# A change to a kernel

A Trainium2 kernel in Tile. Each change is traced through the code before it is run; then its result is given, and at the end why.

## The inputs

From the reference program:

~~~python
kernel_name = 'mk_conv_preact_d2_conv_nchw384_25aa02'
def setup_inputs(seed: int = 0):
    np.random.seed(seed)
    _w = jnp.asarray
    def _rec_inputs():
        import jax
        import jax.numpy as jnp
        _gk = jax.random.key(seed)
        x = -0.0001538 + 1 * jax.random.normal(jax.random.fold_in(_gk, 1), (4, 384, 64, 64), jnp.float32)
        return x
    x = _rec_inputs()
    def _L0_conv_setup():
        import jax, jax.numpy as jnp
        import numpy as np
        DIM = 384
        D_STATE = 16
        D_CONV = 4
        EXPAND = 2
        D_INNER = EXPAND * DIM
        DT_RANK = DIM // 16
        B_SZ, H_SP, W_SP = (4, 64, 64)
        def _silu(v):
            return v * jax.nn.sigmoid(v)
        key = jax.random.key(seed)
        ks = jax.random.split(key, 12)
        s = lambda k, shape, scale: jax.random.normal(k, shape, dtype=jnp.float32) * scale
        x = jax.random.normal(ks[0], (B_SZ, DIM, H_SP, W_SP), dtype=jnp.float32)
        inputs = {'x': x, 'ln_w': jnp.ones((DIM,), jnp.float32), 'ln_b': jnp.zeros((DIM,), jnp.float32), 'in_proj_w': s(ks[1], (2 * D_INNER, DIM), DIM ** (-0.5)), 'conv_w': s(ks[2], (D_INNER, 1, D_CONV), D_CONV ** (-0.5)), 'conv_b': s(ks[3], (D_INNER,), 0.02), 'x_proj_w': s(ks[4], (DT_RANK + 2 * D_STATE, D_INNER), D_INNER ** (-0.5)), 'dt_w': s(ks[5], (D_INNER, DT_RANK), DT_RANK ** (-0.5)), 'dt_b': s(ks[6], (D_INNER,), 0.5) - 4.0, 'A_log': jnp.log(jnp.broadcast_to(jnp.arange(1, D_STATE + 1, dtype=jnp.float32), (D_INNER, D_STATE))), 'D': jnp.ones((D_INNER,), jnp.float32), 'out_proj_w': s(ks[7], (DIM, D_INNER), D_INNER ** (-0.5))}
        return inputs
    _L0_conv_all = _L0_conv_setup()
    _L0_conv_in = {k: v for k, v in _L0_conv_all.items() if k in ('ln_w', 'ln_b', 'in_proj_w', 'conv_w', 'conv_b', 'x_proj_w', 'dt_w', 'dt_b', 'A_log', 'D', 'out_proj_w', )}
    del _L0_conv_all
    def _L1_conv_setup():
        import jax, jax.numpy as jnp
        import numpy as np
        K, P, S, HEADS = (3, 1, 2, 12)
        key = jax.random.key(seed)
        ks = jax.random.split(key, 6)
        B, C, H, W = (8, 384, 64, 64)
        k4h = K ** 4 * HEADS
        return {'x': jax.random.normal(ks[0], (B, C, H, W), jnp.float32), 'attn_w': jax.random.normal(ks[1], (k4h, C), jnp.float32) * 0.02, 'attn_b': jnp.zeros((k4h,), jnp.float32), 'conv_w': jax.random.normal(ks[2], (K * K * C, C), jnp.float32) * np.sqrt(2.0 / (K * K * C)), 'proj_w': jax.random.normal(ks[3], (C, C), jnp.float32) * 0.02, 'proj_b': jnp.zeros((C,), jnp.float32)}
    _L1_conv_all = _L1_conv_setup()
    _L1_conv_in = {k: v for k, v in _L1_conv_all.items() if k in ('attn_w', 'attn_b', 'conv_w', 'proj_w', 'proj_b', )}
    del _L1_conv_all
    return {
        "x": x,
        "L0_conv_ln_w": _L0_conv_in["ln_w"],
        "L0_conv_ln_b": _L0_conv_in["ln_b"],
        "L0_conv_in_proj_w": _L0_conv_in["in_proj_w"],
        "L0_conv_conv_w": _L0_conv_in["conv_w"],
        "L0_conv_conv_b": _L0_conv_in["conv_b"],
        "L0_conv_x_proj_w": _L0_conv_in["x_proj_w"],
        "L0_conv_dt_w": _L0_conv_in["dt_w"],
        "L0_conv_dt_b": _L0_conv_in["dt_b"],
        "L0_conv_A_log": _L0_conv_in["A_log"],
        "L0_conv_D": _L0_conv_in["D"],
        "L0_conv_out_proj_w": _L0_conv_in["out_proj_w"],
        "L1_conv_attn_w": _L1_conv_in["attn_w"],
        "L1_conv_attn_b": _L1_conv_in["attn_b"],
        "L1_conv_conv_w": _L1_conv_in["conv_w"],
        "L1_conv_proj_w": _L1_conv_in["proj_w"],
        "L1_conv_proj_b": _L1_conv_in["proj_b"],
    }
~~~

## The kernel

This version passes the check below. Parts that the changes do not touch are left out, as marked.

~~~python
import concourse.bass as bass
import concourse.tile as tile
from concourse import mybir
from concourse._compat import with_exitstack
F32 = mybir.dt.float32
AF = mybir.ActivationFunctionType
ALU = mybir.AluOpType
AX = mybir.AxisListType
P = 128
C = 384
NCB = C // P
DI = 768
NJ = DI // P
NS = 16
RK = 24
KC = 4
TM = 241
CG = 32
NQ = DI // CG
NG = NS // 4
# ... lines 21 to 81 stand in the diff
    lnb = load("lnb", [P, NCB])
    win = load("win", [P, NCB, 2 * DI])
    cw = load("cw", [P, NJ, KC])
# ... lines 85 to 93 stand in the diff
    wout = load("wout", [P, NJ, NCB, P])
    cdiag = wp.tile([P, NJ, KC, P], F32, tag="cdiag", name="cdiag")
# ... lines 96 to 324 stand in the diff
    B, _, H, W = out.shape
    NR = 4
    NW = W // 2
    NT = H // (2 * NR)
    ROWS = 2 * NR + 1
    NA = HEADS * KK * KK
    NH = NA // 2
    scale = float(HD) ** -0.5
    _, ident, _, _ = consts
    wp = ctx.enter_context(tc.tile_pool(name="wp1", bufs=1))
    io = ctx.enter_context(tc.tile_pool(name="io1", bufs=2))
    act = ctx.enter_context(tc.tile_pool(name="act1", bufs=2))
    pa = ctx.enter_context(tc.tile_pool(name="pa", bufs=1, space=bass.MemoryType.PSUM))
    pv = ctx.enter_context(tc.tile_pool(name="pv", bufs=2, space=bass.MemoryType.PSUM))
    pt = ctx.enter_context(tc.tile_pool(name="pt", bufs=2, space=bass.MemoryType.PSUM))
    po = ctx.enter_context(tc.tile_pool(name="po", bufs=2, space=bass.MemoryType.PSUM))
    def load(name, shape):
        t = wp.tile(shape, F32, tag=name, name=name)
        nc.sync.dma_start(t, w[name])
        return t
    wa = load("wa", [P, NCB, NA])
    ab = load("ab", [1, NA])
    wv = load("wv", [P, NCB, KK, C])
    wpr = load("wpr", [P, NCB, NCB, P])
    pb = load("pb", [P, NCB])
    ones = wp.tile([1, P], F32, tag="ones", name="ones")
    nc.gpsimd.memset(ones, 1.0)
    nc.vector.tensor_scalar_mul(wa, wa, 0.25)
    carry = None
    for b in range(B):
        for t in range(NT):
            first, last = t == 0, t == NT - 1
            lo = 1 if first else 0
            xr = io.tile([P, NCB, ROWS, W], F32, tag="xr", name="xr")
            for cb in range(NCB):
                nc.sync.dma_start(
                    xr[:, cb, lo:, :],
                    x1[b, :, (2 * NR * t + lo - 1) * W : (2 * NR * t + ROWS - 1) * W].rearrange(
                        "(p cb) (r w) -> p cb r w", cb=NCB, w=W
                    )[:, cb],
                )
            xp = act.tile([P, 3, NCB, ROWS, NW], F32, tag="xp", name="xp")
            nc.gpsimd.memset(xp[:, 0, :, :, 0:1], 0.0)
            if first:
                nc.gpsimd.memset(xp[:, :, :, 0, :], 0.0)
            for kj in range(3):
                j0 = 1 if kj == 0 else 0
                w0 = 2 * j0 + kj - 1
                for odd in range(2):
                    r0 = 1 if odd else 2 * lo
                    i0 = NR + 1 if odd else lo
                    i1 = ROWS if odd else NR + 1
                    nc.scalar.activation(
                        xp[:, kj, :, i0:i1, j0:],
                        xr[:, :, r0:ROWS:2, w0 : W - 2 + kj : 2],
                        AF.Identity,
                        bias=bi1[:, b : b + 1],
                        scale=sc1[:, b : b + 1],
                    )
            xf = xp.rearrange("p kj cb r w -> p kj cb (r w)")
            def pixel(q):
                ki, kj = divmod(q, 3)
                row = (0, NR + 1, 1)[ki]
                return xf[:, kj, :, row * NW : (row + NR) * NW]
            t2 = act.tile([P, NCB, NR * NW], F32, tag="t2", name="t2")
            t3 = act.tile([P, NCB, NR * NW], F32, tag="t3", name="t3")
            nc.vector.tensor_add(t2, pixel(4), pixel(5))
            nc.vector.tensor_add(t3, pixel(7), pixel(8))
            nc.vector.tensor_add(t2, t2, t3)
            psa = pa.tile([P, 2, 512], F32, tag="psa", name="psa")
            for h in range(2):
                nc.tensor.matmul(
                    psa[:, h, :NH], ones, ab[:, h * NH : (h + 1) * NH], start=True, stop=False
                )
                for cb in range(NCB):
                    nc.tensor.matmul(
                        psa[:, h, :NH],
                        t2[:, cb, :],
                        wa[:, cb, h * NH : (h + 1) * NH],
                        start=False,
                        stop=(cb == NCB - 1),
                    )
            at = act.tile([P, 2, NH // KK, KK], F32, tag="at", name="at")
            mx = act.tile([P, 2, NH // KK], F32, tag="mx", name="mx")
            for h in range(2):
                logits = psa[:, h, :NH].rearrange("p (a q) -> p a q", q=KK)
                nc.vector.reduce_max(mx[:, h, :], logits, AX.X)
                nc.vector.tensor_sub(
                    at[:, h], logits, mx[:, h, :].unsqueeze(2).to_broadcast([P, NH // KK, KK])
                )
            nc.scalar.activation(at, at, AF.Exp, scale=scale)
            rs = act.tile([P, 2, NH // KK], F32, tag="rs", name="rs1")
            nc.vector.reduce_sum(rs, at, AX.X)
            nc.vector.reciprocal(rs, rs)
            nc.vector.tensor_mul(at, at, rs.unsqueeze(3).to_broadcast([P, 2, NH // KK, KK]))
            a4 = at.rearrange("p h a q -> p (h a q)").rearrange("p (n o q) -> p n o q", n=HEADS, q=KK)
            acc = act.tile([P, KK, C], F32, tag="acc", name="acc")
            for q in range(KK):
                pix = pixel(q)
                psv = pv.tile([P, C], F32, tag="psv", name="psv")
# ... lines 425 to 432 left out
                prod = acc if q == 0 else act.tile([P, KK, C], F32, tag="prod", name="prod", bufs=3)
                nc.vector.tensor_mul(
                    prod.rearrange("p o (n d) -> p n o d", d=HD),
                    a4[:, :, :, q : q + 1].to_broadcast([P, HEADS, KK, HD]),
                    psv.rearrange("p (n d) -> p n d", d=HD).unsqueeze(2).to_broadcast([P, HEADS, KK, HD]),
# ... lines 438 to 442 left out
            if first:
# ... lines 444 to 447 left out
            for o in range(KK):
                ki, kj = divmod(o, 3)
                pst = pt.tile([P, NCB, P], F32, tag="pst", name="pst")
                for cb in range(NCB):
                    nc.tensor.transpose(pst[:, cb, :], acc[:, o, cb * P : (cb + 1) * P], ident)
                dst = fold[:, :, ki : ki + 2 * NR - 1 : 2, kj : kj + W - 1 : 2]
                nc.vector.tensor_add(dst, dst, pst.rearrange("p cb (r w) -> p cb r w", w=NW))
            carry = fold
            ot = io.tile([P, NCB, ROWS, W], F32, tag="ot", name="ot")
            spans = [(lo, 2 * NR)] + ([(2 * NR, ROWS)] if last else [])
            for r0, r1 in spans:
                n = (r1 - r0) * W
                for cb in range(NCB):
                    pso = po.tile([P, 512], F32, tag="pso", name="pso")
                    for cc in range(NCB):
                        nc.tensor.matmul(
                            pso[:, :n],
                            wpr[:, cc, cb, :],
                            fold[:, cc, r0:r1, 1 : W + 1],
                            start=(cc == 0),
                            stop=(cc == NCB - 1),
                        )
                    nc.vector.scalar_tensor_tensor(
                        ot[:, cb, r0:r1, :],
                        pso[:, :n].rearrange("p (r w) -> p r w", w=W),
                        pb[:, cb : cb + 1],
                        xr[:, cb, r0:r1, :],
                        ALU.add,
                        ALU.add,
                    )
            hi = spans[-1][1]
            y0 = 2 * NR * t - 1
            for cb in range(NCB):
                nc.sync.dma_start(
                    out[b].rearrange("(p cb) h w -> p cb h w", cb=NCB)[:, cb, y0 + lo : y0 + hi, :],
                    ot[:, cb, lo:hi, :],
                )
@with_exitstack
def layers(ctx, tc, w, out):
    nc = tc.nc
    x = w["x"]
    B, _, H, W = x.shape
    dram = ctx.enter_context(tc.tile_pool(name="dram", bufs=1, space=bass.MemoryType.DRAM))
    cp = ctx.enter_context(tc.tile_pool(name="cp", bufs=1))
    x1 = dram.tile([B, C, H * W], F32, tag="x1", name="x1")
    blk12 = cp.tile([P, P], F32, tag="blk12", name="blk12")
    nc.sync.dma_start(blk12, w["blk12"])
    ident = cp.tile([P, P], F32, tag="ident", name="ident")
    nc.sync.dma_start(ident, w["ident"])
    eps = cp.tile([P, 1], F32, tag="eps", name="eps")
    nc.gpsimd.memset(eps, 1e-5)
    one = cp.tile([P, 1], F32, tag="one", name="one")
    nc.gpsimd.memset(one, 1.0)
    sc1 = cp.tile([P, B], F32, tag="sc1", name="sc1")
    bi1 = cp.tile([P, B], F32, tag="bi1", name="bi1")
    consts = (blk12, ident, eps, one)
    mamba_layer(tc, x.rearrange("b c h w -> b c (h w)"), w, x1, sc1, bi1, consts)
    outlook_layer(tc, x1, w, out, sc1, bi1, consts)
def layouts(inputs):
    import numpy as np
    g = {k: np.asarray(v) for k, v in inputs.items()}
    c = np.ascontiguousarray
    def inner(v):
        v = v.reshape(NJ, P, *v.shape[1:])
        return c(np.swapaxes(v, 0, 1))
    a = {}
    a["x"] = c(g["x"])
    a["lnw"] = c(g["L0_conv_ln_w"].reshape(P, NCB))
    a["lnb"] = c(g["L0_conv_ln_b"].reshape(P, NCB))
    a["win"] = c(g["L0_conv_in_proj_w"].T.reshape(P, NCB, 2 * DI))
    a["cw"] = inner(g["L0_conv_conv_w"].reshape(DI, KC))
    a["cbias"] = inner(g["L0_conv_conv_b"])
    wx = g["L0_conv_x_proj_w"]
    a["wx"] = inner(np.concatenate([wx[RK:], wx[:RK]], 0).T)
    a["wdt"] = c(g["L0_conv_dt_w"].T)
    a["dtb"] = inner(g["L0_conv_dt_b"])
    a["alog"] = c(
        g["L0_conv_A_log"].reshape(NQ, CG, NG, 4).transpose(3, 1, 0, 2).reshape(P, NQ, NG)
    )
    a["dvec"] = inner(g["L0_conv_D"])
    a["wout"] = c(inner(g["L0_conv_out_proj_w"].T).reshape(P, NJ, P, NCB).transpose(0, 1, 3, 2))
    a["wa"] = c(g["L1_conv_attn_w"].T.reshape(P, NCB, -1))
    a["ab"] = c(g["L1_conv_attn_b"].reshape(1, -1))
    a["wv"] = c(g["L1_conv_conv_w"].reshape(KK, C, C).transpose(2, 0, 1).reshape(P, NCB, KK, C))
    wpr = g["L1_conv_proj_w"].T.reshape(NCB, P, P, NCB)
    a["wpr"] = c(wpr.transpose(1, 0, 3, 2))
    a["pb"] = c(g["L1_conv_proj_b"].reshape(P, NCB))
    f = np.float32
    a["ident"] = np.eye(P, dtype=f)
    a["avg"] = np.full((P, P), 1.0 / C, f)
# ... lines 538 to 546 stand in the diff
    import concourse.bacc as bacc
    from concourse.bass_utils import run_bass_kernel_spmd
    arrays = {f"in_{k}": v for k, v in layouts(inputs).items()}
    nc = bacc.Bacc("TRN2", target_bir_lowering=False, num_devices=1)
    w = {
        k[3:]: nc.dram_tensor(k, v.shape, F32, kind="ExternalInput").ap() for k, v in arrays.items()
    }
    out = nc.dram_tensor("out", arrays["in_x"].shape, F32, kind="ExternalOutput").ap()
    with tile.TileContext(nc) as tc:
        layers(tc, w, out)
    r = run_bass_kernel_spmd(nc, [arrays], core_ids=[0])
    return r.results[0]["out"]
~~~

## The check

Each version is built for the chip and then run in the instruction-level simulator with its race detector on. The run must end, and the outputs must be finite and agree with the reference within bounds. A version can fail by a data race, a semaphore race, a deadlock, NaN or inf, wrong values, a read of memory that it has not written, or a refusal by the build. The simulator fills memory that was never written with NaN and refuses most reads of bytes that still belong to an earlier tile. Tile gives a tile its slot at its first write; tiles of one tag take their slots in the order in which the code first writes them, while other ready work may be reordered; a deadlock over slots is found when the kernel is built. The race detector takes semaphore waits and drains, with what follows from them, as order. Queue order serves between TensorE's matmuls and transposes, except in the row-tile case below; on another engine it does not order a compute instruction's write after an earlier compute instruction's read, whatever the distance. It also counts as data races, when nothing orders them, two engines on one PSUM bank and 32-partition quadrant, reads included; two matmuls from different row tiles of one tiling mode into one bank and quadrant; and two Pool instructions in which different Q7 cores both read or both write the same 16 partitions, the cores being counted from each operand's start partition. A wait on an engine's compute instruction covers its earlier compute instructions. Most reads of SBUF or PSUM bytes last written under another tensor's name are refused, padding included.

## Change 1, to the kernel above

~~~diff
--- before.py
+++ after.py
@@ -21,61 +21,82 @@
 HEADS = 12
 HD = C // HEADS
 KK = 9
-def group_norm_coeffs(nc, small, psum, blk12, eps, mv, sc, bi):
+class InOrder:
+    def __init__(self, tc, engine):
+        self.tc = tc
+        self.engine = engine
+    def __getattr__(self, name):
+        issue = getattr(self.engine, name)
+        def call(*args, **kwargs):
+            return self.tc.keep_in_program_order(issue(*args, **kwargs))
+        return call
+def group_norm_coeffs(pe, ve, gp, small, psum, blk12, mhalf, mv, sc, bi):
     pm = psum.tile([P, 2, TM], F32, tag="mm", name="pm")
     for cb in range(NCB):
-        nc.tensor.matmul(pm[:, 0, 0:1], blk12, mv[:, cb, 0:1], start=(cb == 0), stop=(cb == NCB - 1))
+        pe.matmul(pm[:, 0, 0:1], blk12, mv[:, cb, 0:1], start=(cb == 0), stop=(cb == NCB - 1))
     mg = small.tile([P, 1], F32, tag="mg", name="mg")
-    nc.vector.tensor_copy(mg, pm[:, 0, 0:1])
+    ve.tensor_copy(mg, pm[:, 0, 0:1])
     dev = small.tile([P, NCB], F32, tag="dev", name="dev")
-    nc.vector.tensor_scalar(dev, mv[:, :, 0], mg, None, ALU.subtract)
-    nc.vector.tensor_mul(dev, dev, dev)
-    nc.vector.tensor_add(dev, dev, mv[:, :, 1])
+    ve.tensor_scalar(dev, mv[:, :, 0], mg, None, ALU.subtract)
+    ve.tensor_mul(dev, dev, dev)
+    ve.tensor_add(dev, dev, mv[:, :, 1])
     pv = psum.tile([P, 2, TM], F32, tag="mm", name="pv")
     for cb in range(NCB):
-        nc.tensor.matmul(pv[:, 0, 0:1], blk12, dev[:, cb : cb + 1], start=(cb == 0), stop=(cb == NCB - 1))
-    sd = small.tile([P, 1], F32, tag="sd", name="sd")
-    nc.scalar.activation(sd, pv[:, 0, 0:1], AF.Sqrt, bias=eps)
-    nc.vector.reciprocal(sc, sd)
-    nc.vector.scalar_tensor_tensor(bi, mg, -1.0, sc, ALU.mult, ALU.mult)
+        pe.matmul(pv[:, 0, 0:1], blk12, dev[:, cb : cb + 1], start=(cb == 0), stop=(cb == NCB - 1))
+    ve.tensor_scalar_add(sc, pv[:, 0, 0:1], 1e-5)
+    gp.tensor_tensor(sc, sc, mhalf, ALU.pow)
+    ve.scalar_tensor_tensor(bi, mg, -1.0, sc, ALU.mult, ALU.mult)
 @with_exitstack
 def mamba_layer(ctx, tc, x, w, x1, sc1, bi1, consts):
     nc = tc.nc
     B, _, L = x.shape
     blk12, ident, eps, one = consts
+    pe, ve, ae, gp, sp = (
+        InOrder(tc, e) for e in (nc.tensor, nc.vector, nc.scalar, nc.gpsimd, nc.sync)
+    )
     wp = ctx.enter_context(tc.tile_pool(name="wp", bufs=1))
     small = ctx.enter_context(tc.tile_pool(name="small", bufs=2))
-    io = ctx.enter_context(tc.tile_pool(name="io", bufs=4))
+    io = ctx.enter_context(tc.tile_pool(name="io", bufs=3))
     front = ctx.enter_context(tc.tile_pool(name="front", bufs=1))
     cross = ctx.enter_context(tc.tile_pool(name="cross", bufs=2))
     rep = ctx.enter_context(tc.tile_pool(name="rep", bufs=3))
     scan = ctx.enter_context(tc.tile_pool(name="scan", bufs=5))
     dram = ctx.enter_context(tc.tile_pool(name="dscr", bufs=3, space=bass.MemoryType.DRAM))
     pmm = ctx.enter_context(tc.tile_pool(name="pmm", bufs=2, space=bass.MemoryType.PSUM))
-    prx = ctx.enter_context(tc.tile_pool(name="prx", bufs=1, space=bass.MemoryType.PSUM))
+    pbb = ctx.enter_context(tc.tile_pool(name="pbb", bufs=1, space=bass.MemoryType.PSUM))
     pda = ctx.enter_context(tc.tile_pool(name="pda", bufs=1, space=bass.MemoryType.PSUM))
     py = ctx.enter_context(tc.tile_pool(name="py", bufs=1, space=bass.MemoryType.PSUM))
-    def load(name, shape, engine=nc.sync):
+    def load(name, shape):
         t = wp.tile(shape, F32, tag=name, name=name)
-        engine.dma_start(t, w[name])
+        sp.dma_start(t, w[name])
         return t
+    mhalf = wp.tile([P, 1], F32, tag="mhalf", name="mhalf")
+    gp.memset(mhalf, -0.5)
+    XT = 256
+    NX = L // XT
     coeffs = {}
-    XT = 256
-    def x_stats(b):
-        st = small.tile([P, NCB, L // XT, 6], F32, tag="xst", name="xst", bufs=1)
-        for i in range(L // XT):
-            xs = io.tile([P, NCB, XT], F32, tag="xt", name="xs")
-            nc.sync.dma_start(xs, x[b, :, i * XT : (i + 1) * XT].rearrange("(p cb) l -> p cb l", cb=NCB))
-            for cb in range(NCB):
-                nc.vector.bn_stats(st[:, cb, i, :], xs[:, cb, :])
+    xstats = {}
+    def x_load(b, i):
+        if i == 0:
+            xstats[b] = small.tile([P, NCB, NX, 6], F32, tag="xst", name="xst", bufs=1)
+        xs = io.tile([P, NCB, XT], F32, tag="xt", name="xs")
+        sp.dma_start(xs, x[b, :, i * XT : (i + 1) * XT].rearrange("(p cb) l -> p cb l", cb=NCB))
+        return xs
+    def x_stat(b, i, xs):
+        st = xstats[b]
+        for cb in range(NCB):
+            ve.bn_stats(st[:, cb, i, :], xs[:, cb, :])
+    def x_coeffs(b):
         mv = small.tile([P, NCB, 2], F32, tag="mv", name="mv")
         for cb in range(NCB):
-            nc.vector.bn_aggr(mv[:, cb, :], st[:, cb].rearrange("p a s -> p (a s)"))
+            ve.bn_aggr(mv[:, cb, :], xstats[b][:, cb].rearrange("p a s -> p (a s)"))
         sc = small.tile([P, 1], F32, tag="sc0", name="sc0")
         bi = small.tile([P, 1], F32, tag="bi0", name="bi0")
-        group_norm_coeffs(nc, small, pmm, blk12, eps, mv, sc, bi)
+        group_norm_coeffs(pe, ve, gp, small, pmm, blk12, mhalf, mv, sc, bi)
         coeffs[b] = (sc, bi)
-    x_stats(0)
+    for i in range(NX):
+        x_stat(0, i, x_load(0, i))
+    x_coeffs(0)
     avg = load("avg", [P, P])
     onesc = load("onesc", [P, 1])
     lnw = load("lnw", [P, NCB])
@@ -85,9 +106,8 @@
     cbias = load("cbias", [P, NJ])
     wx = load("wx", [P, NJ, 2 * NS + RK])
     wdt = wp.tile([2 * NS + RK, DI], F32, tag="wdt", name="wdt")
-    nc.sync.dma_start(wdt[2 * NS :, :], w["wdt"])
+    sp.dma_start(wdt[2 * NS :, :], w["wdt"])
     dtb = load("dtb", [P, NJ])
-    erep = load("erep", [P, 4, P])
     ssum = load("ssum", [P, CG])
     alog = load("alog", [P, NQ, NG])
     dvec = load("dvec", [P, NJ])
@@ -96,229 +116,370 @@
     ddiag = wp.tile([P, NJ, P], F32, tag="ddiag", name="ddiag")
     for j in range(NJ):
         for k in range(KC):
-            nc.gpsimd.tensor_scalar(cdiag[:, j, k, :], ident, cw[:, j, k : k + 1], None, ALU.mult)
-        nc.gpsimd.tensor_scalar(ddiag[:, j, :], ident, dvec[:, j : j + 1], None, ALU.mult)
+            gp.tensor_scalar(cdiag[:, j, k, :], ident, cw[:, j, k : k + 1], None, ALU.mult)
+        gp.tensor_scalar(ddiag[:, j, :], ident, dvec[:, j : j + 1], None, ALU.mult)
     aneg = wp.tile([P, NQ, NG], F32, tag="aneg", name="aneg")
-    nc.scalar.activation(aneg, alog, AF.Exp)
-    nc.vector.tensor_scalar_mul(aneg, aneg, -1.0)
-    mhalf = wp.tile([P, 1], F32, tag="mhalf", name="mhalf")
-    nc.gpsimd.memset(mhalf, -0.5)
+    ae.activation(aneg, alog, AF.Exp)
+    ve.tensor_scalar_mul(aneg, aneg, -1.0)
+    chunks = [(b, ci, t0, min(TM, L - t0)) for b in range(B) for ci, t0 in enumerate(range(0, L, TM))]
+    NC = -(-L // TM)
+    NU = NQ // 2
     halo = {}
-    def front_part(b, t0, t):
-        sc, bi = coeffs[b]
-        xt = io.tile([P, NCB, XT], F32, tag="xt", name="xt")
-        nc.sync.dma_start(xt[:, :, :t], x[b, :, t0 : t0 + t].rearrange("(p cb) l -> p cb l", cb=NCB))
-        u = front.tile([P, NCB, TM], F32, tag="u", name="u")
-        nc.scalar.activation(u[:, :, :t], xt[:, :, :t], AF.Identity, bias=bi, scale=sc)
-        ps = pmm.tile([P, 2, TM], F32, tag="mm", name="ps_ln")
+    class Chunk:
+        pass
+    live = {}
+    def f_load(c):
+        c.xt = io.tile([P, NCB, XT], F32, tag="xt", name="xt")
+        sp.dma_start(
+            c.xt[:, :, : c.t], x[c.b, :, c.t0 : c.t0 + c.t].rearrange("(p cb) l -> p cb l", cb=NCB)
+        )
+    def f_norm(c):
+        t = c.t
+        sc, bi = coeffs[c.b]
+        c.u = u = front.tile([P, NCB, TM], F32, tag="u", name="u", bufs=2)
+        ae.activation(u[:, :, :t], c.xt[:, :, :t], AF.Identity, bias=bi, scale=sc)
+        c.ps = pmm.tile([P, 2, TM], F32, tag="mm", name="ps_ln")
         for cb in range(NCB):
-            nc.tensor.matmul(ps[:, 0, :t], avg, u[:, cb, :t], start=(cb == 0), stop=(cb == NCB - 1))
-        nc.vector.tensor_sub(u[:, :, :t], u[:, :, :t], ps[:, 0:1, :t].to_broadcast([P, NCB, t]))
-        sq = front.tile([P, NCB, TM], F32, tag="sq", name="sq")
-        nc.scalar.activation(sq[:, :, :t], u[:, :, :t], AF.Square)
-        half = (t + 1) // 2
-        spans = [(0, half), (half, t - half)]
+            pe.matmul(c.ps[:, 0, :t], avg, u[:, cb, :t], start=(cb == 0), stop=(cb == NCB - 1))
+    def f_center(c):
+        t, u = c.t, c.u
+        ve.tensor_sub(u[:, :, :t], u[:, :, :t], c.ps[:, 0:1, :t].to_broadcast([P, NCB, t]))
+        c.sq = front.tile([P, NCB, TM], F32, tag="sq", name="sq")
+        ae.activation(c.sq[:, :, :t], u[:, :, :t], AF.Square)
+    def f_var(c):
+        half = (c.t + 1) // 2
+        c.spans = [(0, half), (half, c.t - half)]
         pv = pmm.tile([P, 2, TM], F32, tag="mm", name="ps_var")
-        vs = front.tile([P, 2], F32, tag="vs", name="vs")
-        for i, (k0, n) in enumerate(spans):
+        for i, (k0, n) in enumerate(c.spans):
             for cb in range(NCB):
-                nc.tensor.matmul(
-                    pv[:n, 0, i : i + 1], sq[:, cb, k0 : k0 + n], onesc, start=(cb == 0), stop=(cb == NCB - 1)
-                )
-            nc.vector.tensor_scalar_add(vs[:n, i : i + 1], pv[:n, 0, i : i + 1], 1e-5)
-            nc.gpsimd.tensor_tensor(vs[:n, i : i + 1], vs[:n, i : i + 1], mhalf[:n], ALU.pow)
-        pr = pmm.tile([P, 2, TM], F32, tag="mm", name="ps_rs")
-        for i, (k0, n) in enumerate(spans):
-            nc.tensor.matmul(
-                pr[:, 0, k0 : k0 + n],
-                vs[:n, i : i + 1].to_broadcast([n, P]),
+                pe.matmul(
+                    pv[:n, i, 0:1], c.sq[:, cb, k0 : k0 + n], onesc, start=(cb == 0), stop=(cb == NCB - 1)
+                )
+        c.vs = front.tile([P, 2], F32, tag="vs", name="vs")
+        for i, (k0, n) in enumerate(c.spans):
+            ve.tensor_scalar_add(c.vs[:n, i : i + 1], pv[:n, i, 0:1], 1e-5)
+    def f_root(c):
+        for i, (k0, n) in enumerate(c.spans):
+            gp.tensor_tensor(c.vs[:n, i : i + 1], c.vs[:n, i : i + 1], mhalf[:n], ALU.pow)
+        c.ps = pmm.tile([P, 2, TM], F32, tag="mm", name="ps_rs")
+        for i, (k0, n) in enumerate(c.spans):
+            pe.matmul(
+                c.ps[:, 0, k0 : k0 + n],
+                c.vs[:n, i : i + 1].to_broadcast([n, P]),
                 ident[:n, :n],
                 start=True,
                 stop=True,
             )
-        nc.vector.tensor_mul(u[:, :, :t], u[:, :, :t], pr[:, 0:1, :t].to_broadcast([P, NCB, t]))
+    def f_scale(c):
+        t, u = c.t, c.u
+        ve.tensor_mul(u[:, :, :t], u[:, :, :t], c.ps[:, 0:1, :t].to_broadcast([P, NCB, t]))
         for cb in range(NCB):
-            nc.scalar.activation(
+            ae.activation(
                 u[:, cb, :t], u[:, cb, :t], AF.Identity, bias=lnb[:, cb : cb + 1], scale=lnw[:, cb : cb + 1]
             )
-        def project(jj):
-            pp = pmm.tile([P, 2, TM], F32, tag="mm", name="ps_in")
-            for h in range(2):
-                for cb in range(NCB):
-                    nc.tensor.matmul(
-                        pp[:, h, :t],
-                        win[:, cb, (2 * jj + h) * P : (2 * jj + h + 1) * P],
-                        u[:, cb, :t],
-                        start=(cb == 0),
-                        stop=(cb == NCB - 1),
-                    )
-            return pp
-        xb = front.tile([P, NJ, KC - 1 + TM], F32, tag="xb", name="xb")
-        if t0 == 0:
-            nc.vector.memset(xb[:, :, 0 : KC - 1], 0.0)
-        else:
-            nc.scalar.copy(xb[:, :, 0 : KC - 1], halo[b])
-        for jj in range(NJ // 2):
-            pp = project(jj)
-            nc.scalar.copy(xb[:, 2 * jj : 2 * jj + 2, KC - 1 : KC - 1 + t], pp[:, :, :t])
-        if t0 + t < L:
-            halo[b] = small.tile([P, NJ, KC - 1], F32, tag="halo", name="halo")
-            nc.scalar.copy(halo[b], xb[:, :, t : t + KC - 1])
-        xc = cross.tile([P, NJ, TM], F32, tag="xc", name="xc")
-        for jj in range(NJ // 2):
-            pp = pmm.tile([P, 2, TM], F32, tag="mm", name="ps_cv")
-            for h in range(2):
-                j = 2 * jj + h
-                for k in range(KC):
-                    nc.tensor.matmul(
-                        pp[:, h, :t], cdiag[:, j, k, :], xb[:, j, k : k + t], start=(k == 0), stop=(k == KC - 1)
-                    )
-                nc.scalar.activation(xc[:, j, :t], pp[:, h, :t], AF.Identity, bias=cbias[:, j : j + 1])
-        zs = cross.tile([P, NJ, TM], F32, tag="zs", name="zs")
-        for jj in range(NJ // 2):
-            pp = project(NJ // 2 + jj)
-            nc.scalar.copy(zs[:, 2 * jj : 2 * jj + 2, :t], pp[:, :, :t])
-        nc.scalar.activation(xc[:, :, :t], xc[:, :, :t], AF.Silu)
-        nc.scalar.activation(zs[:, :, :t], zs[:, :, :t], AF.Silu)
+    def project(c, jj, dst):
+        t = c.t
+        pp = pmm.tile([P, 2, TM], F32, tag="mm", name="ps_in")
+        for h in range(2):
+            for cb in range(NCB):
+                pe.matmul(
+                    pp[:, h, :t],
+                    win[:, cb, (2 * jj + h) * P : (2 * jj + h + 1) * P],
+                    c.u[:, cb, :t],
+                    start=(cb == 0),
+                    stop=(cb == NCB - 1),
+                )
+        ae.copy(dst, pp[:, :, :t])
+    def f_x(c, jj):
+        t = c.t
+        if jj == 0:
+            c.xb = front.tile([P, NJ, KC - 1 + TM], F32, tag="xb", name="xb")
+            if c.t0 == 0:
+                ve.memset(c.xb[:, :, 0 : KC - 1], 0.0)
+            else:
+                ae.copy(c.xb[:, :, 0 : KC - 1], halo[c.b])
+        project(c, jj, c.xb[:, 2 * jj : 2 * jj + 2, KC - 1 : KC - 1 + t])
+        if jj == NJ // 2 - 1 and c.t0 + t < L:
+            halo[c.b] = small.tile([P, NJ, KC - 1], F32, tag="halo", name="halo")
+            ae.copy(halo[c.b], c.xb[:, :, t : t + KC - 1])
+    def f_conv(c, jj):
+        t = c.t
+        if jj == 0:
+            c.xc = cross.tile([P, NJ, TM], F32, tag="xc", name="xc", bufs=3)
+        pp = pmm.tile([P, 2, TM], F32, tag="mm", name="ps_cv")
+        for h in range(2):
+            j = 2 * jj + h
+            for k in range(KC):
+                pe.matmul(
+                    pp[:, h, :t], cdiag[:, j, k, :], c.xb[:, j, k : k + t], start=(k == 0), stop=(k == KC - 1)
+                )
+        for h in range(2):
+            j = 2 * jj + h
+            ae.activation(c.xc[:, j, :t], pp[:, h, :t], AF.Identity, bias=cbias[:, j : j + 1])
+    def f_z(c, jj):
+        if jj == 0:
+            c.zs = cross.tile([P, NJ, TM], F32, tag="zs", name="zs", bufs=3)
+        project(c, NJ // 2 + jj, c.zs[:, 2 * jj : 2 * jj + 2, : c.t])
+    def f_gates(c):
+        t = c.t
+        ae.activation(c.xc[:, :, :t], c.xc[:, :, :t], AF.Silu)
+        ae.activation(c.zs[:, :, :t], c.zs[:, :, :t], AF.Silu)
+    def f_bc(c):
+        t = c.t
         px = pmm.tile([P, 2, TM], F32, tag="mm", name="ps_xd")
         for j in range(NJ):
-            nc.tensor.matmul(
-                px[: 2 * NS + RK, 0, :t], wx[:, j, :], xc[:, j, :t], start=(j == 0), stop=(j == NJ - 1)
+            pe.matmul(
+                px[: 2 * NS + RK, 0, :t], wx[:, j, :], c.xc[:, j, :t], start=(j == 0), stop=(j == NJ - 1)
             )
-        xd = front.tile([2 * NS + RK, TM], F32, tag="xd", name="xd", bufs=2)
-        nc.scalar.copy(xd[:, :t], px[: 2 * NS + RK, 0, :t])
+        c.xd = front.tile([2 * NS + RK, TM], F32, tag="xd", name="xd")
+        ae.copy(c.xd[:, :t], px[: 2 * NS + RK, 0, :t])
         bcd = dram.tile([2, NG, 4, TM], F32, tag="bcd", name="bcd")
-        nc.sync.dma_start(bcd[:, :, :, :t].rearrange("k g r t -> (k g r) t"), xd[: 2 * NS, :t])
-        bc = []
-        for k in range(2):
-            m = cross.tile([P, NG, TM], F32, tag=f"bc{k}", name=f"bc{k}")
-            for r in range(4):
-                nc.sync.dma_start(
-                    m[CG * r : CG * (r + 1), :, :t], bcd[k, :, r, :t].unsqueeze(0).to_broadcast([CG, NG, t])
-                )
-            bc.append(m)
-        dt = front.tile([P, NJ, TM], F32, tag="dt", name="dt")
+        sp.dma_start(bcd[:, :, :, :t].rearrange("k g r t -> (k g r) t"), c.xd[: 2 * NS, :t])
+        c.bcd = bcd
+    def f_dt(c):
+        t = c.t
+        c.dt = front.tile([P, NJ, TM], F32, tag="dt", name="dt")
         for jj in range(NJ // 2):
             pp = pmm.tile([P, 2, TM], F32, tag="mm", name="ps_dt")
             for h in range(2):
                 j = 2 * jj + h
-                nc.tensor.matmul(
-                    pp[:, h, :t], wdt[2 * NS :, j * P : (j + 1) * P], xd[2 * NS :, :t], start=True, stop=True
-                )
-                nc.scalar.activation(dt[:, j, :t], pp[:, h, :t], AF.Identity, bias=dtb[:, j : j + 1])
-        nc.scalar.activation(dt[:, :, :t], dt[:, :, :t], AF.Softplus)
-        dtx = cross.tile([P, NJ, TM], F32, tag="dtx", name="dtx")
-        nc.vector.tensor_mul(dtx[:, :, :t], dt[:, :, :t], xc[:, :, :t])
-        dtd = dram.tile([NJ, P, TM], F32, tag="dtd", name="dtd")
-        nc.sync.dma_start(dtd[:, :, :t].rearrange("j p t -> p j t"), dt[:, :, :t])
-        dxd = dram.tile([NJ, P, TM], F32, tag="dxd", name="dxd")
-        nc.sync.dma_start(dxd[:, :, :t].rearrange("j p t -> p j t"), dtx[:, :, :t])
-        return xc, zs, dtx, bc, dtd, dxd
+                pe.matmul(
+                    pp[:, h, :t], wdt[2 * NS :, j * P : (j + 1) * P], c.xd[2 * NS :, :t], start=True, stop=True
+                )
+            for h in range(2):
+                j = 2 * jj + h
+                ae.activation(c.dt[:, j, :t], pp[:, h, :t], AF.Identity, bias=dtb[:, j : j + 1])
+        c.bc = []
+        for k in range(2):
+            m = cross.tile([P, NG, TM], F32, tag=f"bc{k}", name=f"bc{k}")
+            for r in range(4):
+                sp.dma_start(
+                    m[CG * r : CG * (r + 1), :, :t], c.bcd[k, :, r, :t].unsqueeze(0).to_broadcast([CG, NG, t])
+                )
+            c.bc.append(m)
+    def f_softplus(c):
+        t = c.t
+        ae.activation(c.dt[:, :, :t], c.dt[:, :, :t], AF.Exp)
+        ae.activation(c.dt[:, :, :t], c.dt[:, :, :t], AF.Ln, bias=1.0)
+        c.dtd = dram.tile([NJ, P, TM], F32, tag="dtd", name="dtd")
+        sp.dma_start(c.dtd[:, :, :t].rearrange("j p t -> p j t"), c.dt[:, :, :t])
+    def f_dtx(c):
+        t = c.t
+        dtx = front.tile([P, NJ, TM], F32, tag="dtx", name="dtx")
+        ve.tensor_mul(dtx[:, :, :t], c.dt[:, :, :t], c.xc[:, :, :t])
+        c.dxd = dram.tile([NJ, P, TM], F32, tag="dxd", name="dxd")
+        sp.dma_start(c.dxd[:, :, :t].rearrange("j p t -> p j t"), dtx[:, :, :t])
+    plan = {
+        0: [f_load],
+        1: [f_norm],
+        2: [f_center],
+        3: [f_var],
+        4: [f_root],
+        5: [f_scale],
+        6: [lambda c: f_x(c, 0)],
+        7: [lambda c: f_x(c, 1)],
+        8: [lambda c: f_x(c, 2)],
+        9: [lambda c: f_conv(c, 0)],
+        10: [lambda c: f_conv(c, 1)],
+        11: [lambda c: f_conv(c, 2)],
+        12: [lambda c: f_z(c, 0)],
+        13: [lambda c: f_z(c, 1)],
+        14: [lambda c: f_z(c, 2), f_gates],
+        15: [f_bc],
+        16: [f_dt],
+        17: [f_softplus, f_dtx],
+    }
+    def front_parts(s):
+        for k in (s // NU + 1, s // NU + 2):
+            if 0 <= k < len(chunks):
+                for part in plan.get(s - NU * (k - 2), []):
+                    if k not in live:
+                        c = live[k] = Chunk()
+                        c.b, c.ci, c.t0, c.t = chunks[k]
+                    part(live[k])
     das = [pda.tile([P, NG * (1 + TM)], F32, tag=f"da{i}", name=f"da{i}") for i in range(2)]
-    turn = [0, None]
+    zeroed = [None, None]
+    bp = pbb.tile([P, 2, TM], F32, tag="bp", name="bp")
+    ND = NG // 2
+    units = {}
     states = {}
-    def scan_part(b, t0, t, parts, st1, ci):
-        xc, zs, dtx, (bb, cc), dtd, dxd = parts
-        seg = 1 + t
-        if turn[1] != t:
-            for d in das:
-                nc.vector.memset(d[:, : NG * seg].rearrange("p (g s) -> p g s", s=seg)[:, :, 0:1], 0.0)
-            turn[1] = t
-        if t0 == 0:
-            states[b] = small.tile([P, NQ, NG], F32, tag="st", name="st")
-            nc.vector.memset(states[b], 0.0)
-        st = states[b]
-        xr = io.tile([P, NCB, XT], F32, tag="xr", name="xr", bufs=2)
-        nc.sync.dma_start(xr[:, :, :t], x[b, :, t0 : t0 + t].rearrange("(p cb) l -> p cb l", cb=NCB))
-        for j in range(NJ):
+    sums = {}
+    class Unit:
+        def __init__(self, n):
+            k, m = divmod(n, NU)
+            self.c = live[k]
+            self.t = self.c.t
+            self.seg = 1 + self.t
+            self.j, h = divmod(m, 2)
+            self.i0 = 2 * h
+            self.q0 = 4 * self.j + self.i0
+            self.first = h == 0
+    def unit(n):
+        if not 0 <= n < NU * len(chunks):
+            return None
+        if n not in units:
+            units[n] = Unit(n)
+        return units[n]
+    def s_fetch(n):
+        u, u2 = unit(n), unit(n + 1)
+        c, t = u.c, u.t
+        u.dtr = u2.dtr = rep.tile([P, 4, TM], F32, tag="dtr", name="dtr")
+        u.dxr = u2.dxr = rep.tile([P, 4, TM], F32, tag="dxr", name="dxr")
+        for m, d in ((u.dxr, c.dxd), (u.dtr, c.dtd)):
+            for r in range(4):
+                sp.dma_start(
+                    m[CG * r : CG * (r + 1), :, :t], d[u.j, :, :t].rearrange("(i c) t -> c i t", c=CG)
+                )
+    def s_inputs(u):
+        c, t = u.c, u.t
+        if c.t0 == 0 and u.q0 == 0:
+            states[c.b] = small.tile([P, NQ, NG], F32, tag="st", name="st")
+            ve.memset(states[c.b], 0.0)
+        u.st = states[c.b]
+        u.h = scan.tile([P, 2 * NG * (1 + TM)], F32, tag="h", name="h")
+        u.h4 = u.h[:, : 2 * NG * u.seg].rearrange("p (k g s) -> p k g s", k=2, g=NG)
+        ae.copy(u.h4[:, :, :, 0:1], u.st[:, u.q0 : u.q0 + 2, :].unsqueeze(3))
+        gp.tensor_mul(
+            u.h4[:, :, ND:, 1:],
+            u.dxr[:, u.i0 : u.i0 + 2, :t].unsqueeze(2).to_broadcast([P, 2, NG - ND, t]),
+            c.bc[0][:, ND:, :t].unsqueeze(1).to_broadcast([P, 2, NG - ND, t]),
+        )
+    def s_inputs2(u):
+        t = u.t
+        ve.tensor_mul(
+            u.h4[:, :, :ND, 1:],
+            u.dxr[:, u.i0 : u.i0 + 2, :t].unsqueeze(2).to_broadcast([P, 2, ND, t]),
+            bp[:, :, :t].unsqueeze(1).to_broadcast([P, 2, ND, t]),
+        )
+    def s_decay(u, k):
+        da, seg = das[k], u.seg
+        if zeroed[k] != seg:
+            ve.memset(da[:, : NG * seg].rearrange("p (g s) -> p g s", s=seg)[:, :, 0:1], 0.0)
+            zeroed[k] = seg
+        for g in range(NG):
+            ae.activation(
+                da[:, g * seg + 1 : (g + 1) * seg],
+                u.dtr[:, u.i0 + k, : u.t],
+                AF.Exp,
+                scale=aneg[:, u.q0 + k, g : g + 1],
+            )
+    def s_scan(u, k):
+        hk = u.h[:, k * NG * u.seg : (k + 1) * NG * u.seg]
+        ve.tensor_tensor_scan(hk, das[k][:, : NG * u.seg], hk, 0.0, ALU.mult, ALU.add)
+    def s_save(u):
+        ae.copy(u.st[:, u.q0 : u.q0 + 2, :].unsqueeze(3), u.h4[:, :, :, u.t : u.t + 1])
+    def s_outputs(u):
+        gp.tensor_mul(
+            u.h4[:, :, :, 1:], u.h4[:, :, :, 1:], u.c.bc[1][:, :, : u.t].unsqueeze(1).to_broadcast([P, 2, NG, u.t])
+        )
+    def s_sum(u):
+        c, t = u.c, u.t
+        if u.first:
             y = py.tile([P, TM], F32, tag="y", name="y")
-            nc.tensor.matmul(y[:, :t], ddiag[:, j, :], xc[:, j, :t], start=True, stop=False, skip_group_check=True)
-            dtr = rep.tile([P, 4, TM], F32, tag="dtr", name="dtr")
-            dxr = rep.tile([P, 4, TM], F32, tag="dxr", name="dxr")
-            for m, d in ((dtr, dtd), (dxr, dxd)):
-                for r in range(4):
-                    nc.sync.dma_start(
-                        m[CG * r : CG * (r + 1), :, :t], d[j, :, :t].rearrange("(i c) t -> c i t", c=CG)
-                    )
-            for i0 in range(0, 4, 2):
-                q0 = 4 * j + i0
-                rx = prx.tile([P, 2, TM], F32, tag="rx", name="rx")
-                for k in range(2):
-                    nc.tensor.matmul(rx[:, k, :t], erep[:, i0 + k, :], dtx[:, j, :t], start=True, stop=True)
-                h = scan.tile([P, 2 * NG * (1 + TM)], F32, tag="h", name="h")
-                h4 = h[:, : 2 * NG * seg].rearrange("p (k g s) -> p k g s", k=2, g=NG)
-                nc.scalar.copy(h4[:, :, :, 0:1], st[:, q0 : q0 + 2, :].unsqueeze(3))
-                nd = NG // 2
-                nc.gpsimd.tensor_mul(
-                    h4[:, :, nd:, 1:],
-                    dxr[:, i0 : i0 + 2, :t].unsqueeze(2).to_broadcast([P, 2, NG - nd, t]),
-                    bb[:, nd:, :t].unsqueeze(1).to_broadcast([P, 2, NG - nd, t]),
-                )
-                nc.vector.tensor_mul(
-                    h4[:, :, :nd, 1:],
-                    rx[:, :, :t].unsqueeze(2).to_broadcast([P, 2, nd, t]),
-                    bb[:, :nd, :t].unsqueeze(1).to_broadcast([P, 2, nd, t]),
-                )
-                for k in range(2):
-                    da = das[turn[0] % 2]
-                    turn[0] += 1
-                    for g in range(NG):
-                        nc.scalar.activation(
-                            da[:, g * seg + 1 : (g + 1) * seg],
-                            dtr[:, i0 + k, :t],
-                            AF.Exp,
-                            scale=aneg[:, q0 + k, g : g + 1],
-                        )
-                    hk = h[:, k * NG * seg : (k + 1) * NG * seg]
-                    nc.vector.tensor_tensor_scan(hk, da[:, : NG * seg], hk, 0.0, ALU.mult, ALU.add)
-                nc.scalar.copy(st[:, q0 : q0 + 2, :].unsqueeze(3), h4[:, :, :, t : t + 1])
-                nc.gpsimd.tensor_mul(
-                    h4[:, :, :, 1:], h4[:, :, :, 1:], cc[:, :, :t].unsqueeze(1).to_broadcast([P, 2, NG, t])
-                )
-                for g in range(NG):
-                    for k in range(2):
-                        i = i0 + k
-                        nc.tensor.matmul(
-                            y[CG * i : CG * (i + 1), :t],
-                            ssum,
-                            h4[:, k, g, 1:],
-                            start=False,
-                            stop=(g == NG - 1),
-                            skip_group_check=True,
-                        )
-            nc.vector.tensor_mul(zs[:, j, :t], y[:, :t], zs[:, j, :t])
-        for c0 in range(0, NCB, 2):
-            n = min(2, NCB - c0)
-            po = pmm.tile([P, 2, TM], F32, tag="mm", name="ps_out")
-            for i in range(n):
-                for j in range(NJ):
-                    nc.tensor.matmul(
-                        po[:, i, :t], wout[:, j, c0 + i, :], zs[:, j, :t], start=(j == 0), stop=(j == NJ - 1)
-                    )
-            nc.vector.tensor_add(xr[:, c0 : c0 + n, :t], xr[:, c0 : c0 + n, :t], po[:, :n, :t])
+            sums[0] = y
+            pe.matmul(y[:, :t], ddiag[:, u.j, :], c.xc[:, u.j, :t], start=True, stop=False, skip_group_check=True)
+        y = sums[0]
+        for g in range(NG):
+            for k in range(2):
+                i = u.i0 + k
+                pe.matmul(
+                    y[CG * i : CG * (i + 1), :t],
+                    ssum,
+                    u.h4[:, k, g, 1:],
+                    start=False,
+                    stop=(g == NG - 1),
+                    skip_group_check=True,
+                )
+        u.y = y
+    def s_gate(u):
+        c, t = u.c, u.t
+        ve.tensor_mul(c.zs[:, u.j, :t], u.y[:, :t], c.zs[:, u.j, :t])
+    st1 = {}
+    def e_load(c):
+        c.xr = io.tile([P, NCB, XT], F32, tag="xr", name="xr", bufs=2)
+        sp.dma_start(
+            c.xr[:, :, : c.t], x[c.b, :, c.t0 : c.t0 + c.t].rearrange("(p cb) l -> p cb l", cb=NCB)
+        )
+    def e_project(c, c0):
+        t = c.t
+        n = min(2, NCB - c0)
+        po = pmm.tile([P, 2, TM], F32, tag="mm", name="ps_out")
+        for i in range(n):
+            for j in range(NJ):
+                pe.matmul(
+                    po[:, i, :t], wout[:, j, c0 + i, :], c.zs[:, j, :t], start=(j == 0), stop=(j == NJ - 1)
+                )
+        c.po = po
+    def e_add(c, c0):
+        t = c.t
+        n = min(2, NCB - c0)
+        ve.tensor_add(c.xr[:, c0 : c0 + n, :t], c.xr[:, c0 : c0 + n, :t], c.po[:, :n, :t])
+    def e_store(c):
+        t = c.t
+        if c.ci == 0:
+            st1[c.b] = small.tile([P, NCB, NC, 6], F32, tag="st1", name="st1")
         for cb in range(NCB):
-            nc.vector.bn_stats(st1[:, cb, ci, :], xr[:, cb, :t])
-        nc.sync.dma_start(x1[b, :, t0 : t0 + t].rearrange("(p cb) l -> p cb l", cb=NCB), xr[:, :, :t])
-    chunks = [(t0, min(TM, L - t0)) for t0 in range(0, L, TM)]
-    steps = [(b, ci, *c) for b in range(B) for ci, c in enumerate(chunks)]
-    st1 = None
-    parts = front_part(0, *chunks[0])
-    for i, (b, ci, t0, t) in enumerate(steps):
-        if ci == 0:
-            st1 = small.tile([P, NCB, len(chunks), 6], F32, tag="st1", name="st1", bufs=1)
-        if ci == 1 and b + 1 < B:
-            x_stats(b + 1)
-        following = None
-        if i + 1 < len(steps):
-            nb, _, n0, n = steps[i + 1]
-            following = front_part(nb, n0, n)
-        scan_part(b, t0, t, parts, st1, ci)
-        parts = following
-        if t0 + t == L:
+            ve.bn_stats(st1[c.b][:, cb, c.ci, :], c.xr[:, cb, :t])
+        sp.dma_start(x1[c.b, :, c.t0 : c.t0 + t].rearrange("(p cb) l -> p cb l", cb=NCB), c.xr[:, :, :t])
+        if c.t0 + t == L:
+            b = c.b
             mv = small.tile([P, NCB, 2], F32, tag="mv", name="mv1")
             for cb in range(NCB):
-                nc.vector.bn_aggr(mv[:, cb, :], st1[:, cb].rearrange("p a s -> p (a s)"))
-            group_norm_coeffs(nc, small, pmm, blk12, eps, mv, sc1[:, b : b + 1], bi1[:, b : b + 1])
+                ve.bn_aggr(mv[:, cb, :], st1[b][:, cb].rearrange("p a s -> p (a s)"))
+            group_norm_coeffs(pe, ve, gp, small, pmm, blk12, mhalf, mv, sc1[:, b : b + 1], bi1[:, b : b + 1])
+    pending = {}
+    last = NU * len(chunks)
+    for s in range(-2 * NU, last + NU):
+        k, m = divmod(s, NU)
+        if 0 <= k < len(chunks) and m == 2:
+            e_load(live[k])
+        if m % 2 == 0 and unit(s + 4) is not None:
+            s_fetch(s + 4)
+        if (u := unit(s + 1)) is not None:
+            s_inputs2(u)
+        if m == NU - 2 and 0 <= k + 1 < len(chunks):
+            c = live[k + 1]
+            ae.copy(bp[:, :, : c.t], c.bc[0][:, :ND, : c.t])
+        if (u := unit(s - 3)) is not None and not u.first:
+            s_gate(u)
+        for i in range(2):
+            if (u := unit(s)) is not None:
+                s_scan(u, i)
+                if i == 1:
+                    s_save(u)
+            if (u := unit(s + 1)) is not None:
+                s_decay(u, i)
+        if (u := unit(s - 1)) is not None:
+            s_outputs(u)
+        if (u := unit(s + 2)) is not None:
+            s_inputs(u)
+        u = unit(s - 2)
+        if u is not None and not u.first:
+            s_sum(u)
+        front_parts(s)
+        e = k - 1
+        if 0 <= e < len(chunks):
+            c = live[e]
+            if m == 4:
+                e_project(c, 0)
+            if m == 5:
+                e_add(c, 0)
+                e_project(c, 2)
+            if m == 6:
+                e_add(c, 2)
+                e_store(c)
+        if u is not None and u.first:
+            s_sum(u)
+        if 0 <= k < len(chunks):
+            b, ci = chunks[k][:2]
+            if b + 1 < B:
+                if ci < NX // 2:
+                    if m in (1, 7):
+                        pending[b + 1] = x_load(b + 1, 2 * ci + m // 7)
+                    if m in (4, 10):
+                        x_stat(b + 1, 2 * ci + m // 10, pending[b + 1])
+                elif ci == NX // 2 and m == 0:
+                    x_coeffs(b + 1)
 @with_exitstack
 def outlook_layer(ctx, tc, x1, w, out, sc1, bi1, consts):
     nc = tc.nc
@@ -538,9 +699,6 @@
     a["blk12"] = np.kron(np.eye(P // 4, dtype=f), np.full((4, 4), 1.0 / 12.0, f)).astype(f)
     a["onesc"] = np.full((P, 1), 1.0 / C, f)
     r = np.arange(P)
-    a["erep"] = c(
-        np.stack([(r[:, None] == CG * i + r[None, :] % CG).astype(f) for i in range(4)], 1)
-    )
     a["ssum"] = (r[:, None] % CG == np.arange(CG)[None, :]).astype(f)
     return a
 def kernel(**inputs):
~~~

### Trace

1. The diff, hunk by hunk.
 - `InOrder` passes each instruction to `tc.keep_in_program_order`.
 - `group_norm_coeffs` drops `sd` and the Sqrt ACTIVATE. It now uses VectorE +1e-5, then GpSimd pow with `mhalf`.
 - Pools: `io` goes from 4 to 3 buffers, `prx` becomes `pbb`, and `erep` goes from the loads and from `layouts`.
 - `x_stats` is split into `x_load`, `x_stat` and `x_coeffs`.
 - The front half is cut into 18 parts, `plan`. `u` gets 2 buffers, `xc` and `zs` 3, `xd` 1, and `dtx` moves to `front` with 1. Softplus becomes Exp then Ln.
 - The scan half becomes units over a step loop. `bp` (PSUM) holds the first two B groups, and `das[k]` is indexed by k.
 - `st1` takes the pool's 2 buffers.

2. SBUF in bytes per partition, each tile rounded up to 32.
 - wp: win 18432, cdiag 12288, wout 9216, ddiag 3072, wdt 3072, wx 1344, avg 512, alog and aneg 768, ssum 128, cw 96, seven small ones 224: 49152.
 - small: xst 1152, st1 2×1248, st 2×384, halo 2×96, five 32-byte tags twice 320: 4928.
 - io: 3×3072 + 2×3072 = 15360.
 - front: u 5824, sq 2912, vs 32, xb 5856, xd 992, dt 5792, dtx 5792: 27200.
 - cross: 3×5792×2 + 4×3872 = 50240. rep: 6×3872 = 23232. scan: 5×7744 = 38720. cp: 1152.
 - Sum 209984. The Trainium skill's SBUF page gives 224 KiB less 16 KiB of scratch, 212992. It fits by about 3000 bytes.

3. PSUM: pmm 2 banks (1928 B each), pbb 1, `da0` and `da1` 3872 B each and so 2 banks each, py 1. That makes 8 of 8, so it fits.

4. Do all first writes find a slot, now that five queues run in program order? With NU = 12, chunk k runs part p at s = 12k-24+p, and unit n is scanned at step n.
 - `h`, 5 slots: first write at n-2 (`ae.copy(u.h4[:, :, :, 0:1]`), last read in `s_sum` at n+2. At step s, `s_inputs(s+2)` is issued before `s_sum(s-2)`, so units s-2 to s+2 are live, exactly five. Unit s-3 was summed at s-1. Closed.
 - `dtr`/`dxr`, 3 slots: the pair is fetched at n-4 and last read at n (`s_decay` and `s_inputs2` for n+1). A fetch at s leaves pairs s, s+2 and s+4. Closed.
 - `xc`, 3: first write at 12k-15. Chunk k-3 was last read at 12(k-3)+12 = 12k-24. `zs`, 3: first write at 12k-12, and chunk k-3 was last read at 12k-19. Both close.
 - `bc0`/`bc1`, 2: written at 12k-8. Chunk k-2 was last read in `s_outputs` at 12k-12. Closed.
 - `u`, 2: spans 12k-23 to 12k-10, while the next starts at 12k-11, so two are live. `xb`, `sq`, `vs`, `xd`, `dt` and `dtx` each end before the following chunk's part.
 - `xr`, 2: loaded at 12k+2, stored at 12k+18. Chunk k+2 loads at 12k+26.
 - `xt`, 3: one `f_load` and one pending `x_load` at most.

5. The tag `mm` has 2 slots; one step cycle by m.
 - m=1: `f_z` pp is consumed, then ps_ln stays. m=2: `f_z` pp uses the other slot, then `f_center` frees ps_ln. m=3: px, then pv, both consumed.
 - m=4: three pp of `f_dt` are consumed, then ps_rs stays, then `e_project(c, 0)` takes the second slot: two live.
 - m=5: `f_scale` frees ps_rs in `front_parts`, `e_add(c, 0)` frees po, and `e_project(c, 2)` allocates. m=6: pp of `f_x` and po are two; `e_add(c, 2)` then frees one, before `group_norm_coeffs` takes pm and pv in turn.
 - m=0 with ci = 8: `x_coeffs` finds no long-lived tile.
 `y`, 1 slot: `s_gate(s-3)` precedes the first-half `s_sum(s-2)` placed at the end of the step, for example unit 1 gated and unit 2 summed at s=4. No cycle appears.

6. Does `bp` hold the right chunk? At s = 12k+10, `s_inputs2` reads it for unit 12k+11, and only then is `ae.copy(bp...` issued for chunk k+1. Step 12k+11 reads it for unit 12k+12. For chunk 0 the copy is at s=-2 and the read at s=-1. Its source was filled at 12k-8, before 12k-2. ScalarE writes fp32, and VectorE takes one PSUM input. Tile orders the write against the earlier reads, and `bp` has its own bank. The shape [P, 2, t], unsqueezed at axis 1, gives B[g] for every k, so the product is right.

7. `das`: for i=0 the scan of unit s reads das[0], then `s_decay(s+1, 0)` overwrites it; the same follows with das[1]. At chunk 16 of a batch, t = 4096-3856 = 240, so seg becomes 241. `zeroed[k] != seg` rewrites the zero columns after the old scan, and again on return to 242. Every column scanned has been written.

8. State: unit n copies `st` at n-2, saved by unit n-12 at n-12. The memset for a new batch goes to a new tile (2 slots), while units n-2 and n-1 save into their own `u.st`. `s_save` reads the last column at n, before `s_outputs` multiplies it at n+1. `halo` is written at part 8 and read by the next chunk's part 6. These hold.

9. First steps and batch change: `s_fetch(0)` at s=-4 needs `dxd` of chunk 0, stored at s=-7. `Unit` reads `live[0]`, made at s=-24. `x_load` gives i = 2ci and 2ci+1 for ci 0 to 7, 16 in all = NX. Coefficients of b+1 come at ci=8, before its `f_norm`; `sc0` has 2 slots. At the end, s runs to last+11, so the final chunk's e-parts at m=4 to 6 and the last gate at m=2 all run.

10. Matmul groups: in `f_var` both columns share one bank, and the second `start=True` clears written bits. The first group has already ended and is only read, and the PSUM page says bits are cleared, not data. In `f_dt` both matmuls start at row 32, the same row tile. The next user of the bank waits for the release by ScalarE. For `y`, the start matmul covers 128 partitions, then 32-column writes follow in queue order with full rows.

11. New operands: `gp.tensor_tensor(sc, sc, mhalf, ALU.pow)` is SBUF only, with `mhalf` set before the first `x_coeffs`. All GpSimd operands start at partition 0. `AF.Ln, bias=1.0` uses an immediate, which the ScalarE page allows; exp(dt) is positive and modest, so ln(1+e) is finite and equals softplus.

12. Weighing: no lasting fault is found. The riskiest new access is the `h` ring, full at five, closed by `s_sum(s-3)` having been issued at s-1. What remains open is the 3 KB SBUF margin and how the builder takes `keep_in_program_order` and the Ln bias. The forecast is a pass.

Verdict before the run: it passes the check (chance of passing: 80 in 100).

### Result

The version passed the check.

## Why change 1 passed

A near version deadlocked:

~~~text
DeadlockException: Deadlock detected!
Tile u_389 (needed by I-390, InstActivation from kernel.py::31) is waiting for a slot of tag 'u' (without tag= or offset=, a tile's tag is its name) of pool 'front' (bufs=1); all of that tag's slots are held by u_280.
If the tiles on a line above must be live at the same time, raise bufs= for their tag or give some of them another tag.
  line 713, in kernel: with tile.TileContext(nc) as tc:
~~~

From that version to this one:

~~~diff
--- before.py
+++ after.py
@@ -137,5 +137,5 @@
         t = c.t
         sc, bi = coeffs[c.b]
-        c.u = u = front.tile([P, NCB, TM], F32, tag="u", name="u")
+        c.u = u = front.tile([P, NCB, TM], F32, tag="u", name="u", bufs=2)
         ae.activation(u[:, :, :t], c.xt[:, :, :t], AF.Identity, bias=bi, scale=sc)
         c.ps = pmm.tile([P, 2, TM], F32, tag="mm", name="ps_ln")
~~~

The place that the near version breaks is the ring of `u`. `f_norm` is part 1, so chunk k first writes `u` at s = 12k-23. The last reader, `f_z(c, 2)`, is part 14, at s = 12k-10. The next chunk's `f_norm` comes at s = 12k-11, one step earlier, so two `u` tiles are live. `bufs=2` gives both a slot; a third is first written at s = 12k+1, after the first has been read.

The near version drops only that argument, and `front` has `bufs=1`. Its message says that `u_389`, needed by an InstActivation, waits for the slot held by `u_280`. These are likely chunks 1 and 0: at s = -11 the `ae.activation` into the new `u` precedes the `f_z(c, 2)` of s = -10. `InOrder` keeps each queue in program order. On TensorE the `ps_ln` matmuls, which read the new tile, stand before the `f_z` matmuls that would release the old one. That is a cycle.

The rule, from the message and the check's statement on slots: a tile needs a free slot at its first write, so the release must not stand behind that write in pinned queues. In the kernel before the change one `u` sufficed, because `front_part` issued the z projections of a chunk before the next chunk's `u`.

The trace in hindsight. The forecast was right. Step 4 decided it: it placed `u` from 12k-23 to 12k-10 with the next start at 12k-11, counted two live tiles, and so named the very overlap that the near version failed on. The recount gives the same 209984 bytes against about 208 KiB, a margin of about 2,800, eight PSUM banks, and five live `h` tiles.

Step 11 rested on a guess that `exp(dt)` is "modest"; no bound was worked out from the inputs. Step 12 left open the SBUF margin, the builder's handling of `keep_in_program_order` and the bias of the Ln; the pass settles all three for the build and the simulator. A run on a chip: not run.

To carry over. When a kernel is cut into parts overlapped across chunks and its queues are pinned to program order, count for each tag how many tiles are live at the next first write, comparing that step with the last reader's; a tile read one step past the next chunk's first write needs a second slot, or its last read issued earlier, where that read stands behind the write, or behind work that waits for it, in the pinned queues.
